# A change to a kernel

A Trainium2 kernel in raw Bass. Each change is traced through the code before it is run; then its result is given, and at the end why.

## The inputs

From the reference program:

~~~python
kernel_name = 'mk_metaformer_d1_conv_nchw384_r4_bbacc4'
~~~

The reference program's inputs, by name, type and shape:

~~~text
x: float32 [4, 96, 56, 56]
L0_conv_xl: float32 [1]
L0_conv_qkv_w: float32 [288, 96]
L0_conv_proj_w: float32 [96, 96]
L0_conv_proj_b: float32 [96]
L0_ffn_gate_w: float32 [96, 4]
L0_ffn_gate_b: float32 [4]
L0_ffn_w1: float32 [4, 96, 384]
L0_ffn_b1: float32 [4, 384]
L0_ffn_w2: float32 [4, 384, 96]
L0_ffn_b2: float32 [4, 96]
~~~

## The kernel

This version passes the check below. Parts that the changes do not touch are left out, as marked.

~~~python
from contextlib import ExitStack
import numpy as np
import concourse.bass as bass
from concourse import mybir
F32 = mybir.dt.float32
F16 = mybir.dt.float16
I32 = mybir.dt.int32
ALU = mybir.AluOpType
ACT = mybir.ActivationFunctionType
AX = mybir.AxisListType
B, C, H, W = 4, 96, 56, 56
SP = 8
G = H // SP
GP = G + 2
N = G * G
K9 = 3 * GP
PT = 2 * W
TU = SP * W // PT
UT = TU * PT
T = G * TU
IMG = H * W
TOK = B * IMG
HEADS = 8
HD = C // HEADS
HALF = 64
ZONE = 32
GROUPS = HEADS * ZONE // 128
E = 4
HID = 4 * C
CH = HID // 128
# ... lines 31 to 33 left out
NEG = -1.0e30
AW = GP * GP + GP
CE = C + E
XC = CE + 2
NP = GP * GP
XR = C + G
# ... lines 40 to 46 stand in the diff
def constants():
    p = np.arange(128)
# ... lines 49 to 51 left out
    onehot = (cell[:, None] == np.arange(G)[None]).astype(np.float64)
    zone = (p[:, None] // ZONE == np.arange(4)[None]).astype(np.float64)
    order = np.tile(np.arange(E)[None], (128, 1))
    table = np.concatenate([np.eye(128), centre, onehot, zone, order], axis=1)
# ... lines 56 to 58 left out
    cells = ((np.arange(IMG) % W) // SP)[None, :] == np.arange(G)[:, None]
    col = np.tile(np.arange(GP), 3)
    near = np.where(np.abs(col[None] - (np.arange(G) + 1)[:, None]) <= 1, 0.0, NEG)
    near = np.tile(np.concatenate([near, np.zeros((G, E))], axis=1), (1, G))
# ... lines 63 to 65 left out
def build(nc, x, xtok, table, inner, cells, near, ones, wqkv, wproj, bproj, projx, gate_w, gate_b, w1, b1, w2, b2, out):
    with ExitStack() as ctx:
        def sb(name, shape, dt=F32):
            return ctx.enter_context(nc.sbuf_tensor(name, shape, dt))
        def sem(name):
            return ctx.enter_context(nc.semaphore(name))
        tab = sb("tab", [128, table.shape[1]])
        at = [0]
# ... lines 74 to 76 left out
        ident = cut(128)
        centring = cut(C)[0:C, :]
        onehot, zone_of, order = cut(G)[0:PT, :], cut(4), cut(E)[0:PT, :]
        ident16 = sb("ident16", [128, 128], F16)
        ones16 = sb("ones16", [128, 128], F16)
        scrap = sb("scrap", [1, 2])
        wqkv_sb = sb("wqkv_sb", [C, 2 * HEADS * ZONE + C])
        wproj_sb = sb("wproj_sb", [CB, CE])
        projx_sb = sb("projx_sb", [C, CB])
        gate_st = sb("gate_st", [C, E])
        gate_c = sb("gate_c", [C, E])
# ... lines 88 to 93 left out
        b2_hl = sb("b2_hl", [128, E * C], F16)
        b2_low = sb("b2_low", [1, E * C], F16)
        xt = sb("xt", [PT, B, T, XC])
        xch = sb("xch", [XR, IMG])
        st1 = sb("st1", [PT, T, 6])
# ... lines 99 to 105 stand in the diff
        rstd2 = sb("rstd2", [PT, T])
# ... lines 107 to 114 stand in the diff
        affs = sb("affs", [PT, 3, T])
        aff16 = sb("aff16", [PT, T, 3 * ZONE], F16)
# ... lines 117 to 120 left out
        qm = sb("qm", [128, GROUPS, 4, HALF])
        kk = sb("kk", [128, GROUPS, N])
# ... lines 123 to 128 stand in the diff
        aoT = sb("aoT", [CB, AW])
        so = sb("so", [3 * ZONE, G, CE], F16)
# ... lines 131 to 133 left out
        gl = sb("gl", [PT, 2, T, E])
        gs = sb("gs", [PT, 3, T])
# ... lines 136 to 151 stand in the diff
        stage = h32[:].rearrange("p i c n -> p (i c n)")
        w1_st = stage[0:CB, 0:E * HID]
        w2_st = stage[:, E * HID:E * HID + E * CH * C]
        ps = ctx.enter_context(nc.psum_tensor("ps", [128, 8, BANK], F32))
        names = """
            tab_in small_in gatew_in weights_in near_in cells_in xa_in0 xa_in1 xa_in2 xa_in3
            xb_in0 xb_in1 xb_in2 xb_in3
# ... lines 159 to 165 stand in the diff
        S = {n: sem(n) for n in names}
        Y, SIDE = 6, 7
# ... lines 168 to 189 stand in the diff
                return None
            part, parts = entry[3:5] or (0, 1)
            return (b + entry[0], entry[1], entry[2]), part, parts
# ... lines 193 to 201 stand in the diff
                    if read_at(b, slot, half):
                        visits.append((read_at(b, slot, half), SIDE))
        number = {v: n for n, (v, _) in enumerate(visits)}
        bank_of = {v: bank for v, bank in visits}
        def place(v):
            return ps[:, bank_of[v], :]
        def reader_of(v):
            return "side_" + READER[v[1]]
        def reads_up_to(v):
            return sum(reader_of(u) == reader_of(v) for u, _ in visits[0:number[v] + 1])
# ... lines 212 to 214 left out
        def last_before_slots(bank):
            return [u for u, where in visits[0:len(BEFORE)] if where == bank][-1]
# ... lines 217 to 224 left out
        def _(sp):
            def load_tokens(b):
                for part, t0, t1 in (("a", 0, T // 2), ("b", T // 2, T)):
# ... lines 228 to 239 stand in the diff
            sp.dma_start(aoT[C:CB, :], inner).then_inc(S["near_in"], 16)
            load_tokens(2)
            sp.wait_ge(S["side_done"], number[(0, "LOG", 3)] + 1)
            load_channels(1)
            load_tokens(3)
            sp.wait_ge(S["weights_set"], 1)
# ... lines 246 to 256 left out
        def _(pool):
# ... lines 258 to 272 left out
            def tokens_low(b, r):
                pool.wait_ge(S["xs_ready"], b * G + r + 1)
                pool.wait_ge(S["xhi_ready"], b * G + r + 1)
                rows = slice(r * TU, (r + 1) * TU)
                pool.tensor_tensor(x16[:, rows, 1, :], xs[:, rows, :], x16[:, rows, 0, :], ALU.subtract
                                   ).then_inc(S["xlo_ready"], 1)
# ... lines 279 to 281 left out
            for b in range(B):
                for slot in range(SLOTS):
# ... lines 284 to 298 stand in the diff
                act.dma_start(dst, src).then_inc(S[name], 16)
            act.wait_ge(S["zeros_set"], 1)
            act.activation(scrap[:, 1:2], scrap[:, 0:1], ACT.Exp)
            act.wait_ge(S["xch_in"], 16)
            for dst, src in ((w1_st[0:C, :], w1), (w1_st[C:CB, :], b1), (w2_st, w2), (b2_st[:], b2)):
                act.dma_start(dst, src).then_inc(S["weights_in"], 16)
            def opened(v):
                act.wait_ge(S["side_done"], number[v] + 1)
                return place(v)
            def split_weights():
                act.wait_ge(S["weights_in"], 64)
                act.activation(w1_hi[:], w1_st, ACT.Copy, scale=WS).then_inc(S["w_hi"], 1)
# ... lines 311 to 324 stand in the diff
                act.wait_ge(S["shifted"], 2 * b + k + 1)
                act.activation(aff[:, t0:t1, :], aff[:, t0:t1, :], ACT.Exp).then_inc(S["exp_ready"], 1)
            def affinities_high(b):
                act.wait_ge(S["aff_ready"], 2 * b + 2)
                if b > 0:
                    act.wait_ge(S["side_done"], number[(b - 1, "AFT", 3)] + 1)
# ... lines 331 to 338 left out
                         ).then_inc(S["side_act"], 1)
            def super_turned(b):
# ... lines 341 to 349 stand in the diff
            def heads_turned(b):
                bank = opened((b, "HET", 0))
                act.copy(aoT[0:C, 0:GP * GP].rearrange("p (i j) -> p i j", j=GP)[:, 1:G + 1, 1:G + 1],
                         bank[0:C, 0:N].rearrange("p (i j) -> p i j", j=G)).then_inc(S["side_act"], 1)
            def projected(b, k):
                rows = project_rows(k)
# ... lines 356 to 361 left out
            def tokens_high(b, r):
                act.wait_ge(S["xs_ready"], b * G + r + 1)
                if b > 0:
                    act.wait_ge(S["xlo_ready"], (b - 1) * G + r + 1)
                    act.wait_ge(S["side_done"], number[(b - 1, "TRN", r)] + 1)
                rows = slice(r * TU, (r + 1) * TU)
                act.copy(x16[:, rows, 0, :], xs[:, rows, :]).then_inc(S["xhi_ready"], 1)
            def tokens_turned(b, r):
                bank = opened((b, "TRN", r))
                if r == 0 and b >= 2:
# ... lines 372 to 384 stand in the diff
                    super_turned(b)
                elif kind == "PRT":
# ... lines 387 to 393 left out
            def hidden_high(i):
# ... lines 395 to 400 left out
                act.activation(hh[:, i % 3, :, 0:UT], z, ACT.Gelu, scale=1.0 / WS).then_inc(S["hh_ready"], 1)
            def hidden_full(i):
                z = ps[:, CH * (i % 2):CH * (i % 2) + CH, 0:UT]
                if i < 2:
                    act.wait_ge(S["weights_set"], 1)
# ... lines 406 to 431 stand in the diff
            tokens_turned(0, 1)
            hidden_high(1)
            hidden_full(1)
            for i in range(ALL):
# ... lines 436 to 440 left out
                    hidden_high(i + 2)
                    hidden_full(i + 2)
# ... lines 443 to 459 stand in the diff
            class Steps:
                def __init__(self, name):
                    self.sem, self.n = S[name], 0
                def mark(self, ins):
                    ins.then_inc(self.sem, 1)
                    self.n += 1
                def settle(self):
                    dve.wait_ge(self.sem, self.n)
                def link(self, ins):
                    self.mark(ins)
                    self.settle()
            n1, n2 = Steps("norm1_step"), Steps("norm2_step")
            at, gt, wt = Steps("attn_step"), Steps("gate_step"), Steps("weights_step")
            def opened(v):
                dve.wait_ge(S["side_done"], number[v] + 1)
# ... lines 475 to 489 stand in the diff
                s.mark(dve.scalar_tensor_tensor(out=m[:, 2, :], in0=m[:, 0, :], scalar=0.25, in1=m[:, 0, :],
                                                op0=ALU.mult, op1=ALU.mult))
                s.link(dve.tensor_scalar(m[:, 1, :], m[:, 1, :], 1.0 / C, eps, ALU.mult, ALU.add))
                return dve.tensor_tensor(m[:, 3, :], m[:, 2, :], m[:, 1, :], ALU.add)
            def statistics(b, t0, t1):
                for part, first, last in (("a", 0, T // 2), ("b", T // 2, T)):
                    if t0 < last and t1 > first:
                        dve.wait_ge(S[f"x{part}_in{b}"], 16)
# ... lines 498 to 508 stand in the diff
                n1.mark(dve.tensor_scalar(rc[:, b, :], rstd, float(C) ** -0.5 / (SP * SP), None, ALU.mult))
            def cell_weights(b):
# ... lines 511 to 523 stand in the diff
                    dve.wait_ge(S["aff_ready"], 2 * b)
                    dve.wait_ge(S["affr_ready"], 2 * b)
                z = opened((b, "LOG", k))[0:PT, 0:(t1 - t0) * NLOG].rearrange("p (t n) -> p t n", n=NLOG)
                n1.mark(dve.tensor_tensor(aff[:, t0:t1, :], z[:, :, 0:K9], per_token(rc[:, b, t0:t1], K9), ALU.mult))
                dve.tensor_copy(xt[:, b, t0:t1, C:CE], z[:, :, K9:NLOG]).then_inc(S["side_dve"], 1)
# ... lines 529 to 564 left out
            def queries(b):
# ... lines 566 to 571 left out
                dve.tensor_copy(vT[:, :, 0:HD], bank[0:N, 2 * GROUPS * N:2 * GROUPS * N + C].rearrange(
                    "n (h d) -> n h d", d=HD)).then_inc(S["side_dve"], 1)
            def shift_scores(b):
                bank = opened((b, "SCO", 0))
                z = bank[:, 0:4 * N].rearrange("p (h n) -> p h n", h=4)
# ... lines 577 to 582 stand in the diff
                at.link(dve.reciprocal(arec[:], heads[:, :, HD]))
                dve.tensor_tensor(ao[:].rearrange("n (h d) -> n h d", d=HD), heads[:, :, 0:HD],
                                  arec[:].unsqueeze(2).to_broadcast([N, HEADS, HD]), ALU.mult
                                  ).then_inc(S["side_dve"], 1)
            def projected(b, k):
                rows = project_rows(k)
# ... lines 589 to 599 left out
            def pixel_statistics(b, r):
                dve.wait_ge(S["side_dve"], reads_up_to((b, "PIX", r)))
                for t in range(r * TU, (r + 1) * TU):
                    ins = dve.bn_stats(st2[:, t, :], xt[:, b, t, 0:C])
                n2.mark(ins)
            def pixel_variance(b):
                n2.settle()
                n2.mark(dve.tensor_tensor(mom2[:, 4, :], st2[:, :, 1], st2[:, :, 4], ALU.add))
                n2.link(variance(n2, st2, mom2, 1e-5))
# ... lines 609 to 615 stand in the diff
                dve.wait_ge(S["norm_ready"], b + 1)
                if b > 0:
                    dve.wait_ge(S["xhi_ready"], (b - 1) * G + r + 1)
                    dve.wait_ge(S["xlo_ready"], (b - 1) * G + r + 1)
                for t in range(r * TU, (r + 1) * TU):
                    ins = dve.tensor_scalar(xs[:, t, :], xt[:, b, t, 0:C], rstd2[:, t:t + 1], mr[:, t:t + 1], ALU.mult,
# ... lines 622 to 625 left out
            def gate_logits(b):
# ... lines 627 to 631 left out
                gt.link(dve.tensor_tensor(g, g, gate_bb[0:PT, :].unsqueeze(1).to_broadcast([PT, T, E]), ALU.add))
                gt.link(dve.tensor_reduce(gs[:, 0, :], g, AX.X, ALU.max))
# ... lines 634 to 653 stand in the diff
                gt.link(dve.reciprocal(gs[:, 2, :], gs[:, 2, :]))
                dve.scalar_tensor_tensor(out=g, in0=g, scalar=1.0 / WS, in1=over_experts(gs[:, 2, :]), op0=ALU.mult,
                                         op1=ALU.mult).then_inc(S["gate_ready"], 1)
            def split_weights():
                dve.wait_ge(S["weights_in"], 64)
                dve.wait_ge(S["w_hi"], 3)
                for hi, lo, src in ((w1_hi[:], w1_lo[:], w1_st), (b2_hl[0:1, :], b2_low[:], b2_st[:]),
                                    (w2_hi[:].rearrange("p a c -> p (a c)"),
                                     w2_lo[:].rearrange("p a c -> p (a c)"), w2_st)):
                    wt.mark(dve.scalar_tensor_tensor(out=lo, in0=src, scalar=WS, in1=hi, op0=ALU.mult,
                                                     op1=ALU.subtract))
                wt.settle()
                dve.memset(scrap[:, 0:1], 0.0).then_inc(S["weights_set"], 1)
# ... lines 667 to 673 stand in the diff
                    super_normalised(b)
# ... lines 675 to 691 left out
            def add_expert(i):
# ... lines 693 to 695 left out
                if slot == 0:
                    dve.wait_ge(S["gate_ready"], b + 1)
                if i > 0:
                    dve.wait_ge(S["sum_done"], i)
                for j in range(TU):
                    t = r * TU + j
                    ins = dve.scalar_tensor_tensor(out=xt[:, b, t, 0:C], in0=ps[0:PT, Y, j * C:(j + 1) * C],
# ... lines 703 to 722 stand in the diff
            dve.tensor_copy(gd[:, :, :, 3], order.unsqueeze(1).to_broadcast([PT, T, E]))
# ... lines 724 to 731 left out
            affinity_weights(0, 0)
# ... lines 733 to 768 stand in the diff
                if first and READER[first[1]] == "dve":
# ... lines 770 to 773 left out
                    side_read(second)
# ... lines 775 to 812 stand in the diff
            def bank(v):
                u = before_in_bank(v)
                if u is not None:
                    pe.wait_ge(S[reader_of(u)], reads_up_to(u))
# ... lines 817 to 836 stand in the diff
                    pe.wait_ge(S["side_act"], reads_up_to((b, "CEN", 0)))
                    pe.wait_ge(S["xch_in"], 16 * (b + 1))
                o = bank((b, "LOG", k))
                for t in range(t0, t1):
                    ins = pe.matmul(o[0:PT, (t - t0) * NLOG:(t - t0 + 1) * NLOG], xch[:, t * PT:(t + 1) * PT],
                                    sfw[:, t // TU, :], start=True, stop=True)
                ins.then_inc(S["side_done"], 1)
# ... lines 844 to 920 left out
            def turn_tokens(b, r):
# ... lines 922 to 924 left out
                for half in range(2):
                    for j in range(TU):
                        c0 = (half * UT + j * PT) // 2
                        ins = pe.transpose(o[0:C, c0:c0 + PT // 2].bitcast(F16), x16[:, r * TU + j, half, :],
                                           ident16[0:PT, 0:PT])
                ins.then_inc(S["side_done"], 1)
# ... lines 931 to 939 stand in the diff
                    sum_super(b, part, parts)
                elif kind == "AFT":
                    turn_affinities(b, k)
                elif kind == "SUPT":
                    turn_super_back(b)
                elif kind == "QKV":
                    queries(b)
                elif kind == "SCO":
                    scores(b)
                elif kind == "PRT":
                    turn_probabilities(b)
                elif kind == "HEA":
                    heads(b)
                elif kind == "HET":
                    turn_heads(b)
                elif kind == "PRO":
                    project(b, k)
                elif kind == "PIX":
                    pixels(b, k)
                elif kind == "TRN":
                    turn_tokens(b, k)
# ... lines 961 to 973 left out
            def second_layer(i):
# ... lines 975 to 987 left out
                for j in range(TU):
                    for c in range(CH):
                        ins = pe.matmul(y[:, j, :], hl[:, i % 2, c, j * PT:j * PT + 128], w2_hi[:, e * CH + c, :],
                                        start=False, stop=(j == TU - 1 and c == CH - 1), skip_group_check=True)
                ins.then_inc(S["y_done"], 1)
            def keep_busy(n):
# ... lines 994 to 1005 stand in the diff
                    pe.matmul(ps[0:CB, 1, 0:E], projx_sb[:], gate_c[:], start=True, stop=True
                              ).then_inc(S["gatew_done"], 1)
                    pe.wait_ge(S["gatew_set"], 2)
                    pe.wait_ge(S["cells_in"], 32)
                    pe.wait_ge(S["ident16_set"], 1)
                if v == (0, "QKV", 0):
                    pe.wait_ge(S["near_in"], 16)
# ... lines 1013 to 1039 stand in the diff
                    side(*side_at(b, slot, 0))
                if i + 2 < ALL:
# ... lines 1042 to 1051 left out
    table, inner, cells, near, ones = constants()
# ... lines 1053 to 1083 left out
~~~

## The check

Each version is built for the chip and then run in the instruction-level simulator with its race detector on. The run must end, and the outputs must be finite and agree with the reference within bounds. A version can fail by a data race, a semaphore race, a deadlock, NaN or inf, wrong values, a read of memory that it has not written, or a refusal by the build. The simulator fills memory that was never written with NaN and refuses most reads of bytes that still belong to an earlier tile.

## Change 1, to the kernel above

~~~diff
--- before.py
+++ after.py
@@ -40,7 +40,7 @@
 NLOG = K9 + E
 HALF_T = (0, 16, T)
 QUARTER_T = (0, 8, 16, 22, T)
-NORMAL = {0: 2, 4: 3, 9: 4, 12: 5, 16: 6}
+NORMAL = {0: 2, 3: 3, 8: 4, 13: 5, 17: 6}
 SLOTS = G * E
 ALL = B * SLOTS
 FW = UT + 128 - PT
@@ -99,7 +99,7 @@
         mom1 = sb("mom1", [PT, 4, T])
         rstd1 = sb("rstd1", [PT, B, T])
         rc = sb("rc", [PT, B, T])
-        cellw = sb("cellw", [PT, G * (TU * N + G)])
+        cellw = sb("cellw", [PT, T, G])
         affr = sb("affr", [PT, G * (TU * NP + GP)])
         st2 = sb("st2", [PT, T, 6])
         mom2 = sb("mom2", [PT, 5, T])
@@ -107,8 +107,7 @@
         mr = sb("mr", [PT, T])
         newt = sb("newt", [PT, 2, T])
         seed = sb("seed", [PT, T], I32)
-        sg = sb("sg", [N, C])
-        sgm = sb("sgm", [N, 1])
+        sg = sb("sg", [C, NP])
         sfw = sb("sfw", [XR, G, NLOG])
         aff = sb("aff", [PT, T, K9])
         affn = sb("affn", [PT, T, K9])
@@ -123,6 +122,7 @@
         vT = sb("vT", [N, HEADS, HD + 1])
         peak = sb("peak", [128, 4])
         prob = sb("prob", [128, 4, N])
+        pden = sb("pden", [128, 4, N])
         probT = sb("probT", [N, 4, 128])
         arec = sb("arec", [N, HEADS])
         ao = sb("ao", [N, C])
@@ -136,16 +136,13 @@
         gw = sb("gw", [PT, T, 3 * 7])
         gd = sb("gd", [PT, T, E, 4])
         ga = sb("ga", [PT, T, E])
+        ge = sb("ge", [PT, T, E])
+        gden = sb("gden", [PT, T, E])
         h32 = sb("h32", [128, 2, CH, UT])
         hh = sb("hh", [128, 3, CH, FW], F16)
         hl = sb("hl", [128, 2, CH, FW], F16)
-        def cell_weight(t):
-            return cellw[:, t * N:(t + 1) * N]
         def super_weight(t):
             return affr[:, t * NP:(t + 1) * NP]
-        def own_cells():
-            return cellw[:].rearrange("p (r q) -> p r q", r=G)[:, :, 0:TU * N].rearrange(
-                "p r (j k) -> p r j k", j=TU)[:, :, :, 0:G]
         def own_super(r0, r1):
             return affr[:].rearrange("p (r q) -> p r q", r=G)[:, r0:r1, 0:TU * NP].rearrange(
                 "p r (j k) -> p r j k", j=TU)[:, :, :, 0:K9]
@@ -159,7 +156,7 @@
             xch_in b2_moved out_stored
             ones_in zeros_set pool_set ident16_set gatew_done gatew_set w_hi weights_set
             cell_ready shifted exp_ready scale_ready aff_ready affr_ready
-            aff_hi aff_lo prob_ready so_hi so_mid norm_ready xs_ready xhi_ready xlo_ready
+            aff_hi aff_lo prob_tanh prob_ready so_hi so_mid norm_ready xs_ready xhi_ready xlo_ready
             gate_shifted gate_exp gate_ready
             side_done side_act side_dve z_done hh_ready h_ready hl_ready y_done sum_done
             norm1_step norm2_step attn_step gate_step weights_step""".split()
@@ -168,22 +165,25 @@
         IDLE = 2
         READER = {"SF": "dve", "CEN": "act", "LOG": "dve", "SFT": "dve", "AFT": "act", "SUPT": "act", "QKV": "dve",
                   "SCO": "dve", "PRT": "act", "HEA": "dve", "HET": "act", "PRO": "dve", "PIX": "dve", "TRN": "act"}
-        BEFORE = ([(0, "SF", 0), (0, "CEN", 0), (0, "LOG", 0), (0, "LOG", 1), (0, "LOG", 2), (0, "LOG", 3),
-                   (0, "SFT", 0), (0, "AFT", 0), (0, "SUPT", 0), (0, "AFT", 1), (0, "QKV", 0), (0, "AFT", 2),
-                   (0, "SCO", 0), (0, "AFT", 3), (0, "PRT", 0), (0, "HEA", 0), (0, "HET", 0), (0, "PRO", 0),
-                   (0, "PRO", 1)] + [(0, "PIX", r) for r in range(G)] + [(1, "SF", 0), (1, "CEN", 0), (0, "TRN", 0)])
-        BETWEEN = [(0, "TRN", 1)] + [(1, "LOG", k) for k in range(4)]
-        TABLE = {(1, 0): (2, "SF", 0, 0, 4), (1, 1): (2, "SF", 0, 1, 4), (2, 0): (2, "SF", 0, 2, 4),
-                 (2, 1): (2, "SF", 0, 3, 4), (3, 0): (2, "CEN", 0), (3, 1): (0, "TRN", 2),
-                 (4, 0): (1, "SFT", 0, 0, 4), (4, 1): (1, "SFT", 0, 1, 4), (5, 0): (1, "SFT", 0, 2, 4),
-                 (5, 1): (1, "SFT", 0, 3, 4), (6, 0): (1, "SUPT", 0), (6, 1): (1, "AFT", 0), (7, 0): (1, "QKV", 0),
-                 (7, 1): (1, "AFT", 1), (8, 0): (1, "SCO", 0), (8, 1): (0, "TRN", 3), (9, 0): (1, "AFT", 2),
-                 (9, 1): (1, "PRT", 0), (10, 0): (1, "HEA", 0), (10, 1): (1, "AFT", 3), (11, 0): (1, "HET", 0),
-                 (11, 1): (1, "PRO", 0), (12, 0): (1, "PRO", 1), (12, 1): (0, "TRN", 4), (13, 0): (1, "PIX", 0),
-                 (14, 0): (1, "PIX", 1), (15, 0): (1, "PIX", 2), (15, 1): (0, "TRN", 5), (16, 0): (1, "PIX", 3),
-                 (17, 0): (1, "PIX", 4), (18, 0): (1, "PIX", 5), (18, 1): (2, "LOG", 0), (19, 0): (1, "PIX", 6),
-                 (19, 1): (2, "LOG", 1), (20, 0): (2, "LOG", 2), (20, 1): (0, "TRN", 6), (21, 0): (2, "LOG", 3),
-                 (24, 0): (1, "TRN", 0), (26, 0): (1, "TRN", 1)}
+        BEFORE = ([(0, "SF", k) for k in range(4)] + [(0, "CEN", 0)] + [(0, "LOG", k) for k in range(4)]
+                  + [(0, "SFT", 0), (0, "AFT", 0), (0, "SUPT", 0), (0, "AFT", 1), (0, "QKV", 0), (0, "AFT", 2),
+                     (0, "SCO", 0), (0, "AFT", 3), (0, "PRT", 0), (0, "HEA", 0), (0, "HET", 0), (0, "PRO", 0),
+                     (0, "PRO", 1)]
+                  + [(0, "PIX", 0), (1, "SF", 0), (0, "PIX", 1), (1, "SF", 1), (0, "PIX", 2), (1, "SF", 2),
+                     (0, "PIX", 3), (1, "SF", 3), (0, "PIX", 4), (0, "PIX", 5), (0, "PIX", 6), (1, "CEN", 0)]
+                  + [(1, "LOG", k) for k in range(4)] + [(0, "TRN", 0)])
+        BETWEEN = [(0, "TRN", 1)]
+        TABLE = {(2, 0): (0, "TRN", 2), (5, 0): (0, "TRN", 3),
+                 (6, 0): (1, "SFT", 0, 0, 4), (6, 1): (1, "SFT", 0, 1, 4), (7, 0): (1, "SFT", 0, 2, 4),
+                 (7, 1): (1, "SFT", 0, 3, 4), (8, 0): (1, "SUPT", 0), (8, 1): (1, "QKV", 0), (9, 0): (1, "SCO", 0),
+                 (9, 1): (1, "AFT", 0), (10, 0): (1, "AFT", 1), (10, 1): (0, "TRN", 4), (11, 0): (1, "PRT", 0),
+                 (11, 1): (1, "HEA", 0), (12, 0): (1, "HET", 0), (12, 1): (1, "PRO", 0), (13, 0): (1, "PRO", 1),
+                 (13, 1): (1, "AFT", 2), (14, 0): (1, "AFT", 3),
+                 (15, 0): (1, "PIX", 0), (15, 1): (2, "SF", 0), (16, 0): (1, "PIX", 1), (16, 1): (2, "SF", 1),
+                 (17, 0): (1, "PIX", 2), (17, 1): (0, "TRN", 5), (18, 0): (1, "PIX", 3), (18, 1): (2, "SF", 2),
+                 (19, 0): (1, "PIX", 4), (19, 1): (2, "SF", 3), (20, 0): (1, "PIX", 5), (20, 1): (2, "CEN", 0),
+                 (21, 0): (1, "PIX", 6), (21, 1): (0, "TRN", 6), (22, 0): (2, "LOG", 0), (22, 1): (2, "LOG", 1),
+                 (23, 0): (2, "LOG", 2), (23, 1): (2, "LOG", 3), (25, 0): (1, "TRN", 0), (27, 0): (1, "TRN", 1)}
         def side_at(b, slot, half):
             entry = TABLE.get((slot, half))
             if entry is None or b + entry[0] >= B:
@@ -193,9 +193,9 @@
         def read_at(b, slot, half):
             entry = side_at(b, slot, half)
             return entry[0] if entry and entry[1] == entry[2] - 1 else None
-        ROTATE = (SIDE, 5, 4)
-        visits = [(v, Y if v[1] in ("SF", "SFT") else ROTATE[n % 3]) for n, v in enumerate(BEFORE)]
-        visits += [(v, (SIDE, Y)[n % 2]) for n, v in enumerate(BETWEEN)]
+        ROTATE = (SIDE, Y, 5, 4, 3)
+        visits = [(v, ROTATE[n % 5]) for n, v in enumerate(BEFORE)]
+        visits += [(v, SIDE) for v in BETWEEN]
         for b in range(B):
             for slot in range(SLOTS):
                 for half in range(2):
@@ -228,12 +228,7 @@
                     sp.dma_start(xt[:, b, t0:t1, :], xtok[:, b, t0:t1, :]).then_inc(S[f"x{part}_in{b}"], 16)
             def load_channels(b):
                 sp.dma_start(xch[0:C, :], x[:, b * IMG:(b + 1) * IMG]).then_inc(S["xch_in"], 16)
-            for dst, src, name in (
-                    (tab[:], table, "tab_in"), (gate_st[:], gate_w, "gatew_in"), (projx_sb[:], projx, "gatew_in")):
-                sp.dma_start(dst, src).then_inc(S[name], 16)
             load_tokens(0)
-            for dst, src in ((sfw[C:XR, :, :].rearrange("p r n -> p (r n)"), near), (xch[C:XR, :], cells)):
-                sp.dma_start(dst, src).then_inc(S["cells_in"], 16)
             load_channels(0)
             load_tokens(1)
             sp.wait_ge(S["pool_set"], 2)
@@ -284,15 +279,17 @@
                     if slot in NORMAL:
                         tokens_low(b, NORMAL[slot])
                     if b + 1 < B:
-                        if slot == 2:
+                        if slot == 4:
                             affinities_scaled(b + 1)
-                        if slot == 3:
+                        if slot == 6:
                             affinities_low(b + 1)
-                        if slot in (22, 23):
-                            tokens_low(b + 1, slot - 22)
+                        if slot in (23, 24):
+                            tokens_low(b + 1, slot - 23)
         @block.scalar
         def _(act):
             for dst, src, name in (
+                    (tab[:], table, "tab_in"), (gate_st[:], gate_w, "gatew_in"), (projx_sb[:], projx, "gatew_in"),
+                    (sfw[C:XR, :, :].rearrange("p r n -> p (r n)"), near, "cells_in"), (xch[C:XR, :], cells, "cells_in"),
                     (wproj_sb[0:C, 0:C], wproj, "small_in"), (wproj_sb[C:CB, 0:C], bproj, "small_in"),
                     (wqkv_sb[:], wqkv, "small_in"), (gate_bb[:], gate_b.to_broadcast([128, E]), "small_in"),
                     (xhl[C:CB, :, :, :].rearrange("p i h n -> p (i h n)"), ones, "ones_in")):
@@ -311,14 +308,11 @@
                 act.activation(w2_hi[:].rearrange("p a c -> p (a c)"), w2_st, ACT.Copy, scale=WS
                                ).then_inc(S["w_hi"], 1)
                 act.activation(b2_hl[0:1, :], b2_st[:], ACT.Copy, scale=WS).then_inc(S["w_hi"], 1)
-            def cells_turned(b):
+            def cells_centred(b):
                 bank = opened((b, "CEN", 0))
-                if b == 0:
-                    act.wait_ge(S["zeros_set"], 5)
                 for i in range(3):
-                    r0, r1 = max(0, 1 - i), min(G, G + 1 - i)
-                    ins = act.copy(sfw[0:C, r0:r1, i * GP + 1:i * GP + 1 + G],
-                                   bank[0:C, (r0 + i - 1) * G:(r1 + i - 1) * G].rearrange("p (r j) -> p r j", j=G))
+                    ins = act.copy(sfw[0:C, :, i * GP:(i + 1) * GP],
+                                   bank[0:C, i * GP:(i + G) * GP].rearrange("p (r j) -> p r j", j=GP))
                 ins.then_inc(S["side_act"], 1)
             def affinity_exponentials(b, k):
                 t0, t1 = half_tiles(k)
@@ -341,9 +335,9 @@
                 bank = opened((b, "SUPT", 0))
                 act.copy(sfn[:].rearrange("p (i j) -> p i j", j=G), bank[0:C, 0:NP].rearrange("p (i j) -> p i j", j=GP)[
                     :, 1:G + 1, 1:G + 1]).then_inc(S["side_act"], 1)
-            def attention_exponentials(b):
+            def attention_tanh(b):
                 act.wait_ge(S["side_dve"], reads_up_to((b, "SCO", 0)))
-                act.activation(prob[:], prob[:], ACT.Exp, scale=float(HD) ** -0.5).then_inc(S["prob_ready"], 1)
+                act.activation(prob[:], prob[:], ACT.Tanh, scale=0.5 * float(HD) ** -0.5).then_inc(S["prob_tanh"], 1)
             def probabilities_turned(b):
                 bank = opened((b, "PRT", 0))
                 act.copy(probT[:].rearrange("n h m -> n (h m)"), bank[0:N, :]).then_inc(S["side_act"], 1)
@@ -372,13 +366,15 @@
                     act.wait_ge(S["z_done"], (b - 1) * SLOTS)
                 act.copy(xhl[0:C, b % 2, :, r * UT:(r + 1) * UT],
                          bank[0:C, 0:UT].bitcast(F16).rearrange("p (h n) -> p h n", h=2)).then_inc(S["side_act"], 1)
-            def gate_exponentials(b):
+            def gate_tanh(b):
                 act.wait_ge(S["gate_shifted"], b + 1)
-                act.activation(gl[:, b % 2, :, :], gl[:, b % 2, :, :], ACT.Exp).then_inc(S["gate_exp"], 1)
+                if b > 0:
+                    act.wait_ge(S["gate_ready"], b)
+                act.activation(ge[:], gl[:, b % 2, :, :], ACT.Tanh, scale=0.5).then_inc(S["gate_exp"], 1)
             def side_read(v):
                 b, kind, k = v
                 if kind == "CEN":
-                    cells_turned(b)
+                    cells_centred(b)
                 elif kind == "AFT":
                     affinities_turned(b, k)
                 elif kind == "SUPT":
@@ -406,26 +402,26 @@
                 else:
                     act.wait_ge(S["hl_ready"], i - 1)
                 act.activation(h32[:, i % 2, :, :], z, ACT.Gelu, scale=1.0 / WS).then_inc(S["h_ready"], 1)
-            cells_turned(0)
+            cells_centred(0)
+            split_weights()
             affinity_exponentials(0, 0)
             affinity_exponentials(0, 1)
+            act.activation(scrap[:, 1:2], scrap[:, 0:1], ACT.Gelu)
             affinities_high(0)
-            split_weights()
             affinities_turned(0, 0)
             super_turned(0)
             affinities_turned(0, 1)
             affinities_turned(0, 2)
+            attention_tanh(0)
             affinities_turned(0, 3)
-            attention_exponentials(0)
             probabilities_turned(0)
             heads_turned(0)
             projected(0, 0)
             projected(0, 1)
-            cells_turned(1)
             tokens_high(0, 0)
-            gate_exponentials(0)
-            act.activation(scrap[:, 1:2], scrap[:, 0:1], ACT.Gelu)
+            cells_centred(1)
             tokens_turned(0, 0)
+            gate_tanh(0)
             tokens_high(0, 1)
             hidden_high(0)
             hidden_full(0)
@@ -443,17 +439,17 @@
                 if slot in NORMAL:
                     tokens_high(b, NORMAL[slot])
                 if b + 1 < B:
-                    if slot == 1:
+                    if slot == 2:
                         affinity_exponentials(b + 1, 0)
                         affinity_exponentials(b + 1, 1)
-                    if slot == 3:
+                    if slot == 5:
                         affinities_high(b + 1)
-                    if slot == 8:
-                        attention_exponentials(b + 1)
-                    if slot == 22:
+                    if slot == 9:
+                        attention_tanh(b + 1)
+                    if slot == 23:
                         tokens_high(b + 1, 0)
-                    if slot == 23:
-                        gate_exponentials(b + 1)
+                        gate_tanh(b + 1)
+                    if slot == 24:
                         tokens_high(b + 1, 1)
         @block.vector
         def _(dve):
@@ -475,15 +471,15 @@
                 return place(v)
             def per_token(v, n):
                 return v.unsqueeze(2).to_broadcast([PT, v.shape[1], n])
-            def newton(s, y, v):
+            def newton_begin(s, y, v):
                 s.link(dve.tensor_scalar(seed[:], v.bitcast(I32), 1, None, ALU.logical_shift_right))
                 s.link(dve.tensor_scalar(y.bitcast(I32), seed[:], -1, 0x5f3759df, ALU.mult, ALU.add))
-                for _ in range(3):
-                    s.link(dve.tensor_tensor(newt[:, 0, :], y, y, ALU.mult))
-                    s.link(dve.scalar_tensor_tensor(out=newt[:, 1, :], in0=newt[:, 0, :], scalar=-0.5, in1=v,
-                                                    op0=ALU.mult, op1=ALU.mult))
-                    s.link(dve.scalar_tensor_tensor(out=y, in0=newt[:, 1, :], scalar=1.5, in1=y, op0=ALU.add,
-                                                    op1=ALU.mult))
+            def newton_step(s, y, v):
+                s.link(dve.tensor_tensor(newt[:, 0, :], y, y, ALU.mult))
+                s.link(dve.scalar_tensor_tensor(out=newt[:, 1, :], in0=newt[:, 0, :], scalar=-0.5, in1=v, op0=ALU.mult,
+                                                op1=ALU.mult))
+                s.link(dve.scalar_tensor_tensor(out=y, in0=newt[:, 1, :], scalar=1.5, in1=y, op0=ALU.add,
+                                                op1=ALU.mult))
             def variance(s, st, m, eps):
                 s.mark(dve.tensor_tensor(m[:, 0, :], st[:, :, 1], st[:, :, 4], ALU.subtract))
                 s.link(dve.tensor_tensor(m[:, 1, :], st[:, :, 2], st[:, :, 5], ALU.add))
@@ -498,11 +494,15 @@
                 for t in range(t0, t1):
                     ins = dve.bn_stats(st1[:, t, :], xt[:, b, t, 0:C])
                 n1.mark(ins)
-            def deviation(b):
-                rstd = rstd1[:, b, :]
+            def deviation_begin(b):
                 n1.settle()
                 n1.link(variance(n1, st1, mom1, 1e-6))
-                newton(n1, rstd, mom1[:, 3, :])
+                newton_begin(n1, rstd1[:, b, :], mom1[:, 3, :])
+                newton_step(n1, rstd1[:, b, :], mom1[:, 3, :])
+            def deviation_end(b):
+                rstd = rstd1[:, b, :]
+                newton_step(n1, rstd, mom1[:, 3, :])
+                newton_step(n1, rstd, mom1[:, 3, :])
                 n1.mark(dve.tensor_tensor(xt[:, b, :, CE], mom1[:, 3, :], rstd, ALU.mult))
                 n1.mark(dve.scalar_tensor_tensor(out=xt[:, b, :, CE + 1], in0=st1[:, :, 1], scalar=-1.0,
                                                  in1=st1[:, :, 4], op0=ALU.mult, op1=ALU.subtract))
@@ -511,13 +511,14 @@
                 n1.settle()
                 if b == 0:
                     dve.wait_ge(S["tab_in"], 16)
-                dve.tensor_tensor(own_cells(), rstd1[:, b, :].rearrange("p (r j) -> p r j", r=G).unsqueeze(3).to_broadcast(
-                    [PT, G, TU, G]), onehot.unsqueeze(1).unsqueeze(1).to_broadcast([PT, G, TU, G]), ALU.mult
-                                  ).then_inc(S["cell_ready"], 1)
-            def cells_summed(b):
-                bank = opened((b, "SF", 0))
-                at.link(dve.tensor_scalar(sgm[:], bank[0:N, CE + 1:CE + 2], 0.5, None, ALU.mult))
-                dve.tensor_scalar(sg[:], bank[0:N, 0:C], sgm[:], None, ALU.add).then_inc(S["side_dve"], 1)
+                dve.tensor_tensor(cellw[:], per_token(rstd1[:, b, :], G), onehot.unsqueeze(1).to_broadcast([PT, T, G]),
+                                  ALU.mult).then_inc(S["cell_ready"], 1)
+            def cells_summed(b, k):
+                bank = opened((b, "SF", k))
+                rows = slice(1 + 2 * k, 1 + min(G, 2 * k + 2))
+                dve.tensor_copy(sg[:].rearrange("p (i j) -> p i j", j=GP)[:, rows, 1:G + 1],
+                                bank[0:C, 0:G * (rows.stop - rows.start)].rearrange("p (i j) -> p i j", j=G)
+                                ).then_inc(S["side_dve"], 1)
             def logits(b, k):
                 t0, t1 = QUARTER_T[k], QUARTER_T[k + 1]
                 if b > 0 and k == 0:
@@ -577,6 +578,12 @@
                 at.link(dve.tensor_reduce(peak[:], z, AX.X, ALU.max))
                 dve.tensor_tensor(prob[:], z, peak[:].unsqueeze(2).to_broadcast([128, 4, N]), ALU.subtract
                                   ).then_inc(S["side_dve"], 1)
+            def attention_weights(b):
+                dve.wait_ge(S["prob_tanh"], b + 1)
+                at.link(dve.tensor_scalar(pden[:], prob[:], -1.0, 1.0, ALU.mult, ALU.add))
+                at.link(dve.reciprocal(pden[:], pden[:]))
+                dve.scalar_tensor_tensor(out=prob[:], in0=prob[:], scalar=1.0, in1=pden[:], op0=ALU.add, op1=ALU.mult
+                                         ).then_inc(S["prob_ready"], 1)
             def finish_heads(b):
                 bank = opened((b, "HEA", 0))
                 heads = bank[0:N, 0:HEADS * (HD + 1)].rearrange("n (h d) -> n h d", d=HD + 1)
@@ -609,7 +616,9 @@
             def pixel_deviation(b):
                 if b > 0:
                     dve.wait_ge(S["xs_ready"], b * G)
-                newton(n2, rstd2[:], mom2[:, 3, :])
+                newton_begin(n2, rstd2[:], mom2[:, 3, :])
+                for _ in range(3):
+                    newton_step(n2, rstd2[:], mom2[:, 3, :])
                 dve.scalar_tensor_tensor(out=mr[:], in0=mom2[:, 4, :], scalar=-0.5, in1=rstd2[:], op0=ALU.mult,
                                          op1=ALU.mult).then_inc(S["norm_ready"], 1)
             def normalise(b, r):
@@ -634,20 +643,28 @@
                 dve.tensor_tensor(g, g, over_experts(gs[:, 0, :]), ALU.subtract).then_inc(S["gate_shifted"], 1)
             def gate_ranks(b):
                 g = gl[:, b % 2, :, :]
-                dve.wait_ge(S["gate_exp"], b + 1)
+                dve.wait_ge(S["gate_shifted"], b + 1)
                 for d in range(1, E):
                     ins = dve.tensor_tensor(gw[:, :, (d - 1) * 7 + 3:(d - 1) * 7 + 3 + E - d], g[:, :, d:E],
                                             g[:, :, 0:E - d], ALU.is_gt)
-                gt.mark(ins)
-                gt.link(dve.tensor_reduce(gs[:, 1, :], g, AX.X, ALU.add))
+                gt.link(ins)
                 gt.link(dve.tensor_tensor(
-                    gd[:, :, :, 0:3], gw[:].rearrange("p t (d l) -> p t d l", l=7)[:, :, :, 3:7].rearrange("p t d e -> p t e d"),
+                    gd[:, :, :, 0:3],
+                    gw[:].rearrange("p t (d l) -> p t d l", l=7)[:, :, :, 3:7].rearrange("p t d e -> p t e d"),
                     gw[:, :, 2:20].rearrange("p t (d l) -> p t d l", l=6)[:, :, :, 0:E].rearrange("p t d e -> p t e d"),
                     ALU.subtract))
-                gt.link(dve.tensor_reduce(ga[:], gd[:], AX.X, ALU.add))
+                gt.mark(dve.tensor_reduce(ga[:], gd[:], AX.X, ALU.add))
+            def gate_exponentials(b):
+                dve.wait_ge(S["gate_exp"], b + 1)
+                gt.link(dve.tensor_scalar(gden[:], ge[:], -1.0, 1.0, ALU.mult, ALU.add))
+                gt.link(dve.reciprocal(gden[:], gden[:]))
+                gt.link(dve.scalar_tensor_tensor(out=ge[:], in0=ge[:], scalar=1.0, in1=gden[:], op0=ALU.add,
+                                                 op1=ALU.mult))
+                gt.mark(dve.tensor_reduce(gs[:, 1, :], ge[:], AX.X, ALU.add))
             def gate_weights(b):
                 g = gl[:, b % 2, :, :]
-                gt.link(dve.scalar_tensor_tensor(out=g, in0=ga[:], scalar=1.5, in1=g, op0=ALU.is_lt, op1=ALU.mult))
+                gt.settle()
+                gt.link(dve.scalar_tensor_tensor(out=g, in0=ga[:], scalar=1.5, in1=ge[:], op0=ALU.is_lt, op1=ALU.mult))
                 gt.link(dve.tensor_reduce(gs[:, 2, :], g, AX.X, ALU.add))
                 gt.link(dve.scalar_tensor_tensor(out=gs[:, 2, :], in0=gs[:, 1, :], scalar=1e-9, in1=gs[:, 2, :],
                                                  op0=ALU.mult, op1=ALU.add))
@@ -667,7 +684,7 @@
             def side_read(v):
                 b, kind, k = v
                 if kind == "SF":
-                    cells_summed(b)
+                    cells_summed(b, k)
                 elif kind == "LOG":
                     logits(b, k)
                 elif kind == "SFT":
@@ -703,20 +720,22 @@
                                                    scalar=gl[:, b % 2, t, e:e + 1], in1=xt[:, b, t, 0:C], op0=ALU.mult,
                                                    op1=ALU.add)
                 ins.then_inc(S["sum_done"], 1)
-            for n, what in enumerate((scrap[:], cellw[:], b2_hl[:], affr[:], sfw[0:C, :, :])):
+            for n, what in enumerate((scrap[:], sg[:], b2_hl[:], affr[:])):
                 dve.memset(what, 0.0).then_inc(S["zeros_set"], 1)
-            dve.wait_ge(S["zeros_set"], 5)
+            dve.wait_ge(S["zeros_set"], 4)
             statistics(0, 0, T // 2)
             statistics(0, T // 2, T)
-            deviation(0)
+            deviation_begin(0)
+            deviation_end(0)
             cell_weights(0)
+            for k in range(4):
+                cells_summed(0, k)
             dve.tensor_copy(ident16[:], ident).then_inc(S["ident16_set"], 1)
             dve.wait_ge(S["gatew_done"], 1)
             dve.tensor_copy(gate_c[:], ps[0:C, 0, 0:E]).then_inc(S["gatew_set"], 1)
             dve.wait_ge(S["gatew_set"], 1)
             dve.tensor_copy(sfw[0:C, :, K9:NLOG], gate_c[:].unsqueeze(1).to_broadcast([C, G, E])
                             ).then_inc(S["gatew_set"], 1)
-            cells_summed(0)
             dve.wait_ge(S["gatew_done"], 2)
             dve.wait_ge(S["small_in"], 64)
             dve.tensor_copy(wproj_sb[:, C:CE], ps[0:CB, 1, 0:E]).then_inc(S["gatew_set"], 1)
@@ -733,36 +752,37 @@
             affinity_sums(0, 1)
             affinities_scaled_first(1)
             affinity_weights(0, 1)
-            statistics(1, 0, 7)
+            split_weights()
             super_normalised(0)
-            split_weights()
+            statistics(1, 0, 16)
             dve.wait_ge(S["pool_set"], 4)
             queries(0)
-            statistics(1, 7, 11)
+            statistics(1, 16, 21)
             shift_scores(0)
-            statistics(1, 11, 21)
+            attention_weights(0)
+            statistics(1, 21, T)
+            deviation_begin(1)
             finish_heads(0)
-            statistics(1, 21, T)
+            deviation_end(1)
             projected(0, 0)
             projected(0, 1)
-            deviation(1)
             cell_weights(1)
             for r in range(G):
                 add_pixels(0, r)
+                if r < 4:
+                    cells_summed(1, r)
                 pixel_statistics(0, r)
             pixel_variance(0)
             pixel_deviation(0)
             normalise(0, 0)
             gate_logits(0)
             normalise(0, 1)
-            cells_summed(1)
+            for k in range(4):
+                logits(1, k)
             gate_ranks(0)
+            gate_exponentials(0)
             gate_weights(0)
             low_part(0)
-            for k in range(4):
-                logits(1, k)
-            statistics(2, 0, T)
-            deviation(2)
             for i in range(ALL):
                 b, slot = divmod(i, SLOTS)
                 first, second = read_at(b, slot, 0), read_at(b, slot, 1)
@@ -775,38 +795,44 @@
                 if slot in NORMAL:
                     normalise(b, NORMAL[slot])
                 if b + 1 < B:
-                    if slot == 0:
+                    if slot == 1:
                         affinity_shift(0)
-                    if slot == 1:
+                    if slot == 2:
                         affinity_shift(1)
-                    if slot == 2:
+                    if slot == 4:
                         affinity_sums(b + 1, 0)
                         affinity_sums(b + 1, 1)
-                    if slot == 3:
+                    if slot == 5:
                         affinity_weights(b + 1, 0)
                         affinity_weights(b + 1, 1)
-                    if 13 <= slot <= 19:
-                        pixel_statistics(b + 1, slot - 13)
-                    if slot == 20:
+                    if slot == 10:
+                        attention_weights(b + 1)
+                    if 15 <= slot <= 21:
+                        pixel_statistics(b + 1, slot - 15)
+                    if slot == 22:
                         pixel_variance(b + 1)
                         pixel_deviation(b + 1)
-                    if slot == 21:
+                    if slot == 23:
                         normalise(b + 1, 0)
-                    if slot == 22:
                         gate_logits(b + 1)
-                    if slot == 23:
+                    if slot == 24:
                         normalise(b + 1, 1)
                     if slot == 25:
+                        gate_exponentials(b + 1)
+                    if slot == 26:
                         gate_ranks(b + 1)
-                    if slot == 26:
+                    if slot == 27:
                         gate_weights(b + 1)
                 if b + 2 < B:
-                    if slot == 0:
+                    if slot in (6, 7):
+                        statistics(b + 2, 8 * (slot - 6), 8 * (slot - 5))
+                    if slot in (9, 11):
+                        statistics(b + 2, 16 + 3 * (slot - 9), 16 + 3 * (slot - 7))
+                    if slot == 12:
+                        deviation_begin(b + 2)
+                    if slot == 14:
+                        deviation_end(b + 2)
                         cell_weights(b + 2)
-                if b == 0 and 5 <= slot <= 11:
-                    statistics(3, 4 * (slot - 5), 4 * (slot - 4))
-                if b == 0 and slot == 12:
-                    deviation(3)
                 add_expert(i)
         @block.tensor
         def _(pe):
@@ -817,20 +843,21 @@
                 return place(v)
             def share(n, part, parts):
                 return range(n * part // parts, n * (part + 1) // parts)
-            def sum_cells(b, part, parts):
-                v = (b, "SF", 0)
-                if part == 0:
+            def sum_cells(b, k):
+                if k == 0:
                     pe.wait_ge(S["cell_ready"], b + 1)
-                    bank(v)
-                for t in share(T, part, parts):
-                    ins = pe.matmul(place(v)[0:N, 0:XC], cell_weight(t), xt[:, b, t, :], start=(t == 0), stop=(t == T - 1),
-                                    skip_group_check=True)
-                if part == parts - 1:
-                    ins.then_inc(S["side_done"], 1)
-            def turn_cells(b):
-                pe.wait_ge(S["side_dve"], reads_up_to((b, "SF", 0)))
+                o = bank((b, "SF", k))
+                for r in range(2 * k, min(G, 2 * k + 2)):
+                    c0 = (r - 2 * k) * G
+                    for j in range(TU):
+                        t = r * TU + j
+                        ins = pe.matmul(o[0:C, c0:c0 + G], xt[:, b, t, 0:C], cellw[:, t, :], start=(j == 0),
+                                        stop=(j == TU - 1))
+                ins.then_inc(S["side_done"], 1)
+            def centre_cells(b):
+                pe.wait_ge(S["side_dve"], reads_up_to((b, "SF", 3)))
                 o = bank((b, "CEN", 0))
-                pe.transpose(o[0:C, 0:N], sg[:], ident[0:N, 0:N]).then_inc(S["side_done"], 1)
+                pe.matmul(o[0:C, 0:NP], centring, sg[:], start=True, stop=True).then_inc(S["side_done"], 1)
             def logits(b, k):
                 t0, t1 = QUARTER_T[k], QUARTER_T[k + 1]
                 if k == 0:
@@ -931,9 +958,9 @@
             def side(v, part=0, parts=1):
                 b, kind, k = v
                 if kind == "SF":
-                    sum_cells(b, part, parts)
+                    sum_cells(b, k)
                 elif kind == "CEN":
-                    turn_cells(b)
+                    centre_cells(b)
                 elif kind == "LOG":
                     logits(b, k)
                 elif kind == "SFT":
@@ -994,12 +1021,12 @@
                 for _ in range(n):
                     pe.matmul(ps[:, IDLE, 0:TU * C], ones16[:], ones16[:, 0:C].unsqueeze(1).to_broadcast([128, TU, C]),
                               start=True, stop=True)
+            pe.wait_ge(S["pool_set"], 1)
+            keep_busy(62)
             pe.wait_ge(S["tab_in"], 16)
             pe.wait_ge(S["gatew_in"], 32)
             pe.matmul(ps[0:C, 0, 0:E], centring, gate_st[:], start=True, stop=True).then_inc(S["gatew_done"], 1)
-            pe.wait_ge(S["zeros_set"], 5)
-            pe.wait_ge(S["pool_set"], 1)
-            keep_busy(44)
+            pe.wait_ge(S["zeros_set"], 4)
             for v in BEFORE:
                 if v == (0, "LOG", 0):
                     pe.wait_ge(S["gatew_set"], 1)
@@ -1013,27 +1040,19 @@
                     pe.wait_ge(S["small_in"], 64)
                     pe.wait_ge(S["gatew_set"], 3)
                     pe.wait_ge(S["pool_set"], 7)
-                if v[1] == "PIX":
-                    side(v)
-                    side((1, "SF", 0), v[2], G)
-                elif v == (1, "CEN", 0):
-                    keep_busy(24)
-                    side(v)
-                elif v != (1, "SF", 0):
-                    side(v)
+                side(v)
                 if v[1] in ("SUPT", "QKV", "SCO", "PRT", "HEA", "HET"):
                     keep_busy(3)
             pe.wait_ge(S["weights_set"], 1)
             pe.wait_ge(S["b2_moved"], 16)
             pe.wait_ge(S["ones_in"], 16)
             first_layer(0)
-            for where in (4, 5):
+            for where in (3, 4, 5):
                 pe.wait_ge(S[reader_of(last_before_slots(where))], reads_up_to(last_before_slots(where)))
             first_layer(1)
             for v in BETWEEN:
                 side(v)
-            for v in [u for u in BETWEEN if bank_of[u] == Y]:
-                pe.wait_ge(S[reader_of(v)], reads_up_to(v))
+            pe.wait_ge(S[reader_of(last_before_slots(Y))], reads_up_to(last_before_slots(Y)))
             for i in range(ALL):
                 b, slot = divmod(i, SLOTS)
                 if side_at(b, slot, 0):
~~~

### Trace

1. Hunks in order.
- NORMAL slots move to 0, 3, 8, 13, 17.
- cellw becomes [PT, T, G] and sg becomes [C, NP]; sgm goes; pden, ge and gden are added.
- The cell helpers go, and semaphore prob_tanh is added.
- BEFORE, BETWEEN and TABLE are rewritten. ROTATE covers banks 7, 6, 5, 4, 3.
- Table, gate, near and cells DMAs move from SP to ACT.
- Pool slots shift.
- ACT: cells_centred replaces cells_turned, and Tanh replaces Exp for attention and gate. split_weights moves up, and the Gelu warm-up on scrap moves up.
- DVE: newton is split, cells_summed takes k, and attention_weights and gate_exponentials are added. Memsets drop from five to four, split_weights precedes super_normalised, and slots shift.
- PE: sum_cells takes k, centre_cells is added, keep_busy counts change, and the waits before the slots change.

2. Sizes: G=7, GP=9, NP=81, TU=4, T=28, PT=112, K9=27, NLOG=31. cellw shrinks from 1421 to 196 floats, while pden adds 196, ge and gden 112 each. Space is no issue.

3. Banks in BEFORE, 39 visits.
- SF0..3 take 7, 6, 5, 4, CEN 3, LOG0..3 take 7, 6, 5, 4, and SFT 3. In the middle, PIX0 (n=22) is in 5, (1,SF,0) in 4, PIX1 in 3.
- At the end, (1,LOG,0..3) are in 3, 7, 6, 5 and TRN0 in 4.
- first_layer(0) uses banks 0 to 2; bank 2 has only keep_busy, a PE writer. Before first_layer(1), `for where in (3, 4, 5)` waits for the last readers.
- TRN1 is in 7, where `bank(v)` waits for (1,LOG,1)'s reader. Bank 6 is closed by the wait on last_before_slots(Y).

4. Do the counting waits match each engine's order?
- DVE reads PIX0, (1,SF,0), PIX1, (1,SF,1), through PIX3, (1,SF,3), PIX4..6, then logits(1,0..3). That is visit order.
- ACT reads CEN, AFT0, SUPT, AFT1, AFT2, AFT3, PRT, HET, (1,CEN), TRN0, TRN1. That is also visit order.

5. Are all bytes of sg and sfw written?
- sg is memset, DVE waits `zeros_set` 4, and cells_summed fills rows 1+2k onward, columns 1..7. For k=3 the slice is 7..7, one row, 7 columns. PE waits for SF3's read.
- In cells_centred, i=2 reads bank columns 18..80, giving 7x9. The three copies fill columns 0..26, and gate_c fills 27..30. The removed sfw memset leaves no hole.
- Partitions 96..102 come by DMA, and PE waits `cells_in` 32.
- Rewriting sg for b=1 waits on side_done past (0,CEN), so the old PE read is over.

6. Is the SF arithmetic sound? Each row r runs four matmuls with start at j=0, into seven columns. The PSUM page says a starting matmul clears bits across the bank but not data. The earlier group is already finished, so its sums stay. Centring afterwards replaces the mean subtraction.

7. Tanh forms: exp(x) = (1+tanh(x/2))/(1-tanh(x/2)). Both inputs have their maximum subtracted, so the denominator lies in 1..2 and no zero division arises. The scale is 0.5*HD^-0.5. attention_weights waits prob_tanh b+1 and raises prob_ready. Rewriting ge waits gate_ready b; rewriting g waits gate_exp, so ACT's read is over.

8. Same-engine DVE reads after writes, which the Vector page says need a semaphore: pden is linked twice, and gden and ge are linked. ga is marked, then gate_weights settles. newton_step links each operation. statistics for b+2 covers 0..8, 8..16, 16..22, 22..28, and deviation_begin settles before reading st1.

9. Steady schedule.
- cell_weights(b+2) is at slot 14, and SF(b+2) at 15, 16, 18, 19, then CEN at 20 and LOG at 22 and 23.
- PIX k is at 15+k with pixel_statistics at the same slot.
- SCO at 9, tanh at 9, weights at 10, PRT at (11,0).
- TRN5 at 17 serves first_layer of slot 20, issued at 18; TRN6 at 21 serves slot 24, issued at 22. No cycle appears in the printed lines.

10. Moved ACT split_weights: b2_hl[0:1] is written by ACT after DVE's memset of b2_hl. cells_centred(0) lost its zeros_set wait. Its side_done comes from PE after `pe.wait_ge(S["zeros_set"], 4)`, so the memset is ordered first.

11. Moved Gelu warm-up: `act.activation(scrap[:, 1:2], scrap[:, 0:1], ACT.Gelu)` reads scrap element 0. Who writes that element?
- DVE's first memset writes it, ordered by zeros_set 1.
- DVE's split_weights also writes it: `dve.memset(scrap[:, 0:1], 0.0).then_inc(S["weights_set"], 1)`.
- In the old order Gelu followed gate_exponentials(0), whose gate_shifted wait comes from DVE after that memset, so the read followed the write.

12. Is the new pair ordered, read first?
- ACT order is now split_weights (w_hi reaches 3), exponential (0,0), exponential (0,1) (exp_ready 2), Gelu, affinities_high.
- DVE split_weights waits weights_in 64, w_hi 3 and its own wt steps. w_hi 3 precedes Gelu in ACT's stream, and so does exp_ready 2, the last increment before Gelu. Gelu carries no increment of its own.
- ACT's next increment after Gelu sits in affinities_high or later, behind aff_ready 2. The printed DVE calls before split_weights are affinity_sums, affinities_scaled_first and affinity_weights. Parts of their bodies are left out, but they consume exponentials and produce affinities, so a wait there on ACT's high halves has no visible purpose.

13. Is it ordered the other way, write first? ACT would have to wait weights_set or a later DVE signal before Gelu, directly or through a signal of an engine that had waited for one. It waits only shifted 1 and 2, both raised before DVE's split_weights. hidden_full waits weights_set much later. So ACT reads scrap[:, 0:1] while DVE may write it, with no edge either way. Both values are 0.0, so the numbers stay right, but the accesses still touch the same four bytes. The architecture page says the engines run in parallel and meet only through semaphores.

14. The warm-up's write to scrap[:, 1:2] has only ACT writers. The earlier Exp warm-up's read precedes w_hi 3 in ACT's stream, so DVE's later memset is ordered after it. Only the Gelu read is exposed.

15. Weighing: bank rotation, counts, halo fill, tanh algebra and slot order close on printed lines. The unordered pair on scrap element 0 holds on every schedule, since the missing edge is structural. In time Gelu would usually run first, so only a detector that follows ordering edges reports it. The forecast is a data race in the prologue, between ACT's Gelu warm-up and DVE's weights_set memset. The remaining doubt is a left-out DVE wait on a later ACT increment.

Verdict before the run: it fails with a data race (chance of passing: 24 in 100).

### Result

The version failed with a data race.

~~~text
RaceCondition: Single-core race (core 0)
WRITE(scrap) without proper synchronization with prior op READ(scrap) which is Activation instruction #24, but this WRITE is only synchronized with Activation instructions through #23.
Prior Instruction I-278 : ACT Activation out=[dt.float32@scrap_set+1:[[2, 1], [1, 1]]] in=[dt.float32@scrap_set:[[2, 1], [1, 1]], 0, 1, 0] func=ActivationFunctionType.Gelu 
Current Instruction I-1277 : DVE Memset wait:S[weights_step]>=3 out=[dt.float32@scrap_set:[[2, 1], [1, 1]]] mode=Const constant=0  update:S[weights_set]++1
~~~

## Trying a fix

Steps 11 to 13 found this. The message's prior READ(scrap), Activation #24, is the moved Gelu warm-up; I-1277 is the `weights_set` memset, synchronized only through #23. A separate element for that memset removes the overlap and keeps Gelu early; an added wait would delay one engine.

~~~diff
--- before.py
+++ after.py
@@ -80,5 +80,5 @@
         ident16 = sb("ident16", [128, 128], F16)
         ones16 = sb("ones16", [128, 128], F16)
-        scrap = sb("scrap", [1, 2])
+        scrap = sb("scrap", [1, 4])
         wqkv_sb = sb("wqkv_sb", [C, 2 * HEADS * ZONE + C])
         wproj_sb = sb("wproj_sb", [CB, CE])
@@ -681,5 +681,5 @@
                                                      op1=ALU.subtract))
                 wt.settle()
-                dve.memset(scrap[:, 0:1], 0.0).then_inc(S["weights_set"], 1)
+                dve.memset(scrap[:, 2:3], 0.0).then_inc(S["weights_set"], 1)
             def side_read(v):
                 b, kind, k = v
~~~

The memset after `wt.settle()` now writes element 2, which no printed ACT instruction touches. Its only other printed writer is DVE's first memset, closed by the `zeros_set` wait at 4. Gelu still reads an initialized zero in element 0, and no semaphore count moves. The tensor grows by 8 bytes per partition, against space freed from `cellw`. The main risk is a later fault in the rewritten slot table that this race hid. Chance of passing: 72 in 100.

The patched version passed the check.

The run confirms that moving the marker memset off the Gelu's input closes the race, and that no second fault lay behind it in the simulator; the patched version was not run on a chip. The patch cures the fault: the `weights_set` memset no longer writes a byte that the Gelu touches, and no wait is added. The tensor is 8 bytes per partition larger, of which element 3 has no printed use beyond the opening memset of `scrap[:]`. The banks and slots were not tested hunk by hunk.

## Why change 1 failed

The rule, as the checker applies it: a write must be ordered after another engine's earlier read of the same bytes by an increment that covers that read; one raised before the read does not. The architecture page of the Trainium skill agrees that engines meet only through semaphores. Before the change `gate_shifted` gave the opposite, equally good order. A chip would not compute anything different: both writes store 0.0 and the warm-up's result has no printed reader.

The trace in hindsight. Steps 11 to 13 decided it, and the cause is the real one.

Step 13 is false in "It waits only shifted 1 and 2": before the Gelu, ACT also waits `zeros_set` 1, `xch_in` 16, `side_done` for (0, "CEN", 0) and `weights_in` 64. None of them follows the `weights_set` memset.

Step 14 is false in "has only ACT writers": DVE's opening memset covers `scrap[:]`, both elements, ordered by `zeros_set` 1.

Step 12 rested on affinity bodies of which no line is printed, not only parts left out, and its list of the printed DVE calls before `split_weights` omits `statistics`, `cells_summed` and others; the message settles that doubt, since no increment behind the Gelu had reached DVE. That the Gelu "would usually run first" was a guess; the simulator did meet the read first. The pass of the patched version agrees with the closed checks on banks, counts and halo in the simulator.

To carry over. When a table warm-up or other dummy instruction moves on its engine, list every writer of its scratch input on other engines, marker memsets that exist only to raise a semaphore included, and for each find an increment that orders the write after the dummy's read, or the read after the write.
